# A change to a kernel

A Trainium2 kernel in raw Bass. Each change is traced through the code before it is run; then its result is given, and at the end why.

## The inputs

From the reference program:

~~~python
kernel_name = 'mk_adaln_ffn_d2_seqx_r8_e472f6'
~~~

The reference program's inputs, by name, type and shape:

~~~text
x: float32 [32, 128, 128]
cond_1024: float32 [32, 128]
L0_cond_gate_w: float32 [384, 4]
L0_cond_gate_b: float32 [4]
L0_cond_time_w: float32 [128, 8]
L0_cond_time_b: float32 [8]
L0_cond_ew1: float32 [4, 128, 512]
L0_cond_eb1: float32 [4, 512]
L0_cond_ew2: float32 [4, 512, 128]
L0_cond_eb2: float32 [4, 128]
L0_cond_sw1: float32 [128, 512]
L0_cond_sb1: float32 [512]
L0_cond_sw2: float32 [512, 128]
L0_cond_sb2: float32 [128]
L0_ffn_w_router: float32 [128, 8]
L0_ffn_w_gating: float32 [128, 8]
L0_ffn_w_gate: float32 [8, 128, 512]
L0_ffn_w_up: float32 [8, 128, 512]
L0_ffn_w_down: float32 [8, 512, 128]
L1_cond_W_router: float32 [8, 256]
L1_cond_router_bias: float32 [8]
L1_cond_s_w1: float32 [2, 256, 128]
L1_cond_s_w3: float32 [2, 256, 128]
L1_cond_s_w2: float32 [2, 128, 256]
L1_cond_r_w1: float32 [8, 128, 128]
L1_cond_r_w2: float32 [8, 128, 128]
L1_ffn_U1: float32 [128, 32]
L1_ffn_V1: float32 [32, 512]
L1_ffn_b1: float32 [512]
L1_ffn_U2: float32 [512, 32]
L1_ffn_V2: float32 [32, 128]
L1_ffn_b2: float32 [128]
~~~

## The kernel

This version passes the check below. Parts that the changes do not touch are left out, as marked.

~~~python
from contextlib import ExitStack
import concourse.bass as bass
from concourse import mybir
ALU = mybir.AluOpType
ACT = mybir.ActivationFunctionType
F32 = mybir.dt.float32
F32R = mybir.dt.float32r
AX = mybir.AxisListType.X
P = 128
NB = 32
NT = NB * P
BLK = 512
NBLK = NT // BLK
SEG = (0, 42, 86, 128)
LATE = NBLK - 3
LAG = 5
NH = LAG + 1
NS = 4
NG = 3
NZ = 4
NO = 2
WARM = 2
SM = {}
_at = 0
for _name, _n in [("gw", 12), ("tw", 8), ("wrx", 8), ("wrt", 8), ("rw", 16), ("gb", 4), ("tb", 8), ("rb", 8),
                  ("sb1", 4), ("sb2", 1), ("b1", 4), ("b2", 1), ("cond", 32), ("desc8", 8), ("four", 32),
                  ("tri4", 16), ("group", 19), ("m2", 1), ("slot", 76), ("tri32", 32), ("sample", 128),
                  ("ident", 128), ("ones", 128)]:
    SM[_name] = (_at, _at + _n)
    _at += _n
SMALL = _at
SOON = SM["m2"][1]
AW = 1024
BW = 1536
UP = 2048
DN = 1536
FW = 1184
BIG = 3e38
NGRP = 19
NPAIR = 4 * NGRP
FRONT = 6
UROW = 1024 + 4
DROW = 1024 + 1 + P
NR = 3
class Item:
    def __init__(self, kind, blk, ex, f, last):
        self.kind, self.blk, self.ex, self.f, self.last = kind, blk, ex, f, last
        self.cols = BLK
        self.inplace = kind in "AG" or (kind == "F" and blk >= LATE)
class Order:
    def __init__(self, sem):
        self.sem, self.at = sem, {}
    def add(self, key):
        self.at[key] = len(self.at) + 1
    def of(self, key):
        return self.sem, self.at[key]
def plan():
    items = []
    for blk in range(FRONT):
# ... lines 60 to 62 left out
    for blk in range(FRONT, NBLK):
        items += [Item("A", blk, 0, f, f == 3) for f in range(4)]
    for ex in range(8):
        for blk in range(NBLK):
            items += [Item("B", blk, ex, f, f == 3) for f in range(4)]
    def shared(blk):
        return [Item("S", blk, f // 2, f % 2, False) for f in range(4)]
    def routed(blk):
        return [Item("R", blk, e, 0, e == 7) for e in range(8)]
    def final(blk):
        return [Item("F", blk, 0, f, f == 3) for f in range(4)]
# ... lines 74 to 82 left out
def bc(ap, axis, shape):
    return ap.unsqueeze(axis).to_broadcast(shape)
def build(nc, x_d, small_d, pack_d, wa_d, wb_d, wc_d, wf_d, scr_d, wup_d, wdown_d, out_d):
    with ExitStack() as ctx:
        def sb(name, shape, dt=F32, c=None):
            return (c or ctx).enter_context(nc.sbuf_tensor(name, shape, dt))
        def sem(name):
            return ctx.enter_context(nc.semaphore(name))
        XT = sb("XT", [P, NBLK, BLK])
        XHL = sb("XHL", [P, NBLK, 2, BLK], F32R)
        XH, XL = XHL[:, :, 0, :], XHL[:, :, 1, :]
        XS = XHL[:, :, :, :].rearrange("p b a (s t) -> p (b a s t)", t=P).rearrange("p (s a t) -> p s a t", a=2, t=P)
# ... lines 95 to 97 left out
        ST = sb("ST", [P, 2, BW])
        CWB = sb("CWB", [P, 2, 4 * BLK])
        HH = sb("HH", [P, NH, BLK], F32R)
        HL = sb("HL", [P, NH, BLK], F32R)
        TMP = sb("TMP", [P, 2, BLK])
        CB = sb("CB", [P, 2, BLK])
        LR = sb("LR", [P, NB, 16])
        TP = sb("TP", [P, NB, 8])
# ... lines 106 to 109 left out
        WP = sb("WP", [P, NPAIR])
# ... lines 111 to 121 left out
        GX = sb("GX", [P, NR, 4, 2, P], F32R, actx)
        AC = sb("AC", [P, NB + 4, P], F32, actx)
        WAS = sb("WAS", [P, 2, 2, 512], F32R, actx)
        GWU = sb("GWU", [P, NR, UROW], F32R, actx)
        GWD = sb("GWD", [P, NR, DROW], F32R, actx)
        WM = sb("WM", [P, 2, BLK], F32, actx)
        actx.close()
        Hf = sb("Hf", [P, NS, BLK])
        FOLD = sb("FOLD", [P, 12, 32])
        WBH1 = sb("WBH1", [P, BW], F32R)
        WBL1 = sb("WBL1", [P, BW], F32R)
        WCH = sb("WCH", [P, UP], F32R)
        WCL = sb("WCL", [P, UP], F32R)
        V2H = sb("V2H", [P, P], F32R)
        Sg = sb("Sg", [P, NG, BLK])
        WD = sb("WD", [P, 12, 4, 32], F32R)
        V1H = sb("V1H", [P, BLK], F32R)
        V1L = sb("V1L", [P, BLK], F32R)
        U2S = sb("U2S", [P, 4, 4, 32], F32R)
        V2L = sb("V2L", [P, P], F32R)
        PH = sb("PH", [P, BLK], F32R)
        PS = sb("PS", [P, 2, BLK], F32R)
        QS = sb("QS", [P, BLK], F32R)
        ps = [ctx.enter_context(nc.psum_tensor(f"ps{i}", [P, BLK], F32)) for i in range(8)]
        WBH, WBL = [WBH0, WBH1], [WBL0, WBL1]
        zb, ob, ab = ps[0:NZ], ps[NZ:NZ + NO], ps[NZ + NO:8]
        def S(name):
            return sm[:, SM[name][0]:SM[name][1]]
        def col(name, i=0):
            a = SM[name][0] + i
            return sm[:, a:a + 1]
        f_x = [sem(f"f_x{i}") for i in range(NBLK)]
        f_sm, f_sm2, f_pack = sem("f_sm"), sem("f_sm2"), sem("f_pack")
        f_st = [sem("f_st0"), sem("f_st1")]
        f_wa = [sem(f"f_wa{i}") for i in range(5)]
        f_scr = [[sem(f"f_scr{i}{g}") for g in range(2)] for i in range(2)]
# ... lines 158 to 167 left out
        s_small = sem("s_small")
# ... lines 169 to 174 left out
        s_w_hi, s_w_lo, s_u2 = sem("s_w_hi"), sem("s_w_lo"), sem("s_u2")
        s_fold, s_wd = sem("s_fold"), sem("s_wd")
# ... lines 177 to 179 left out
        s_fin, s_acc = sem("s_fin"), sem("s_acc")
# ... lines 181 to 186 left out
        for k, it in enumerate(items):
# ... lines 188 to 190 left out
        for n, it in enumerate(real):
            it.n = n
        pos = {(it.kind, it.blk, it.ex, it.f): it for it in real}
        def done(kind, blk, ex, f):
            return pos[kind, blk, ex, f].k + LAG
# ... lines 196 to 200 left out
        def when(times, after=0):
            return {t + after: b for b, t in enumerate(times)}
# ... lines 203 to 239 left out
        split_v1, stack_u2, split_v2 = c0 + 9, c0 + 10, c0 + 11
        fold, folded = c0 + 13, c0 + 14
# ... lines 242 to 252 left out
        for it in real:
# ... lines 254 to 273 left out
        def hidden(it):
            if it.kind in "AGF":
                return s_act, it.n + 1
            return (s_gated, n_gated[it.n]) if it.kind == "R" else (s_prod, n_prod[it.n])
        def hidden_place(it):
            return zb[it.z[0] % NZ][:, :] if it.inplace else Hf[:, it.n % NS, :]
        def z_free(z):
            it, j = z_users[z]
            if it.kind == "R":
                return s_gated, n_gated[it.n]
            if it.inplace:
                return lo[it.n]
            return (s_act, it.n + 1) if j == 0 else (s_prod, n_prod[it.n])
        def sg_free(it):
            n = it.n - NG
            while n >= 0:
                if real[n].kind in "BS":
                    return hidden(real[n])
                n -= NG
            return None
        units = {}
        for it in real:
# ... lines 296 to 302 left out
        def o_free(u):
            return (s_fin, u + 1) if u < n_units_ab else (s_ps, u - n_units_ab + 1)
        t_of = {}
        for it in real:
            if it.kind in "GB" and it.last:
                t_of[it.kind, it.blk, it.ex] = len(t_of)
        def acc_done(t):
            return s_acc, 4 * (t + 1) if t < NGRP else 3 * NGRP + t + 1
        def acc_a(b):
            return acc_done(NGRP - 1) if b < FRONT else (s_fin, pos["A", b, 0, 3].u + 1)
        ab_of, ab_done = {}, Order(s_ab)
        small = Order(s_small)
        ph = Order(s_ph)
        w_hi, w_lo = Order(s_w_hi), Order(s_w_lo)
        scr_slots = {}
        for k in range(slots):
# ... lines 319 to 360 left out
            if k in last_mm:
                ab_of["y", last_mm[k]] = len(ab_of)
                small.add(("y", last_mm[k]))
            if k in add_y:
                ab_done.add(("y", add_y[k]))
            if LAG <= k < len(items) + LAG and items[k - LAG] and items[k - LAG].kind == "F":
                if items[k - LAG].new and items[k - LAG].blk < NBLK - 1:
                    ab_of["Q", items[k - LAG].blk] = len(ab_of)
            if k in split_wb:
                w_hi.add(("B",) + split_wb[k])
                w_lo.add(("B",) + split_wb[k])
            if k in split_wc:
                w_hi.add(("C",) + split_wc[k])
                w_lo.add(("C",) + split_wc[k])
            if k == split_v1:
                w_hi.add("v1")
                w_lo.add("v1")
            if k == split_v2:
                w_hi.add("v2")
                w_lo.add("v2")
        ab_user = {i: key for key, i in ab_of.items()}
        def ab_bank(key):
            return ab[ab_of[key] % 2]
        def ab_free(key):
            user = ab_user[ab_of[key] - 2]
            if user == "pick":
                user = "B", "turn", 1
            if user[:2] == ("A", "half"):
                user = "A", 4 * user[2] + 3
            return ab_done.of(user)
        def q_bank(b):
            if b == NBLK - 1:
                return ob[(pos["R", b, 7, 0].u + 1) % NO]
            return ab_bank(("Q", b))
        def pick_place(g):
            v = lambda a: a.rearrange("p (t e) -> p t e", e=8)
            if g:
                return [v(ab_bank("pick")[:, i * 128:i * 128 + 128]) for i in range(3)]
            return v(q2[:, 0:128]), v(q2[:, 128:256]), v(q3[:, 128:256])
        def ph_free(key):
            before = [k for k, v in ph.at.items() if v == ph.at[key] - 1]
            if not before:
                return None
            return (s_ps, before[0][1] + 1) if before[0][0] == "P" else ab_done.of(before[0])
        st_fills = [[], []]
        for k in sorted([*fill_b, *fill_c]):
            if k in fill_b:
                st_fills[fill_b[k] % 2].append(("B", fill_b[k]))
            else:
                st_fills[fill_c[k] % 2].append(("C", fill_c[k]))
        st_count = {key: i + 1 for fills in st_fills for i, key in enumerate(fills)}
        for key in st_fills[1]:
            st_count[key] += 1
        def st_split(key):
            if key[0] == "B":
                return w_lo.of(("B", key[1], 2))
            return [w_lo.of(("C", 0, 512)), w_lo.of(("C", 1, 512)), small.of("fold"), w_lo.of("v2")][key[1]]
        last_a = pos["A", NBLK - 1, 0, 3].n + 1
        load_x = {pos["G", g - NR, 0, 3].k + 1: g for g in range(NR, NGRP)}
        load_d = {pos["G", g - NR, 0, 3].k + LAG + 1: g for g in range(NR, NGRP)}
        gate_slots = {}
        for b in range(NBLK):
            for ex in range(8):
                free = pos["R", b - 1, ex, 0].k if b else done("B", 4 * (ex // 4) + 3, 7, 3)
                gate_slots.setdefault(max(scr_slots["B", b // 4], free) + 1, []).append((b, ex))
        def gate_place(ex):
            return CWB[:, ex // 4, (ex % 4) * BLK:(ex % 4) * BLK + BLK]
        stage_a = [ST[:, 0, 0:AW], ST[:, 1, 0:AW], CWB[:, 0, 0:AW], CWB[:, 0, AW:2 * AW], CWB[:, 1, 0:AW]]
        def tokens(it, part):
            if it.kind == "G":
                return GX[:, it.blk % NR, :, part, :]
            return XS[:, 4 * it.blk:4 * it.blk + 4, part, :] if it.kind == "A" else XHL[:, it.blk, part, :]
        def up_weights(it, j):
            if it.kind in "AG":
                a = it.f * P
                wh, wl = expert_weights(0 if it.kind == "A" else it.blk % NR + 1, 0)
                return wh[:, a:a + P], wl[:, a:a + P]
            if it.kind == "B":
                a = j * 512 + it.f * P
                return WBH[it.ex % 2][:, a:a + P], WBL[it.ex % 2][:, a:a + P]
            a = it.ex * 512 + j * 256 + it.f * P if it.kind == "S" else 1024 + it.ex * P
            return WCH[:, a:a + P], WCL[:, a:a + P]
        def down_weights(it):
            if it.kind in "AG":
                a = it.f * P
                wh, wl = expert_weights(0 if it.kind == "A" else it.blk % NR + 1, 1)
                return wh[:, a:a + P], wl[:, a:a + P]
            a = 1024 + it.f * P
            return WBH[it.ex % 2][:, a:a + P], WBL[it.ex % 2][:, a:a + P]
        def expert_weights(i, h):
            if i == 0:
                return WAS[:, h, 0, :], WAS[:, h, 1, :]
            w = (GWD if h else GWU)[:, (i - 1) % NR, :]
            return w[:, 0:512], w[:, 512:1024]
        def biases(g):
            return GWU[:, g % NR, 1024:UROW].bitcast(F32)
        def result_bias(g):
            return GWD[:, g % NR, 1024:1025].bitcast(F32)
        def result_mask(g):
            return GWD[:, g % NR, 1025:DROW].bitcast(F32)
        def block_sums(b):
            return AC[:, 4 * b:4 * b + 4, :].rearrange("p s t -> p (s t)")
        def low_weights(it):
            i = 2 * it.ex + it.f if it.kind == "S" else 4 + it.ex
            return (WD[:, i, :, :] if it.kind in "SR" else U2S[:, it.f, :, :]).rearrange("p r c -> p (r c)")
        def sync_program(e):
            e.dma_start(XT[:, 0, :], x_d[:, 0:BLK]).then_inc(f_x[0], 16)
            e.dma_start(stage_a[0][:, 0:512], wa_d[:, 0:512]).then_inc(f_wa[0], 16)
            e.dma_start(sm[:, 0:SOON], small_d[:, 0:SOON]).then_inc(f_sm, 16)
            e.dma_start(stage_a[0][:, 512:AW], wa_d[:, 512:AW]).then_inc(f_wa[1], 16)
            for b in range(1, NBLK):
                e.dma_start(XT[:, b, :], x_d[:, b * BLK:(b + 1) * BLK]).then_inc(f_x[b], 16)
            e.dma_start(stage_a[1], wa_d[:, AW:2 * AW]).then_inc(f_st[1], 16)
            for i in range(2, 5):
                e.dma_start(stage_a[i], wa_d[:, i * AW:(i + 1) * AW]).then_inc(f_wa[i], 16)
# ... lines 476 to 479 left out
            for k in range(slots):
# ... lines 481 to 527 left out
                if k in load_d:
                    g = load_d[k]
                    e.wait_ge(s_fin, pos["G", g - NR, 0, 3].u + 1)
                    load_down(e, g, found[g])
                if k in fill_b:
                    ex = fill_b[k]
                    slot = ex % 2
                    if ex > 1:
                        i = st_fills[slot].index(("B", ex))
                        e.wait_ge(*st_split(st_fills[slot][i - 1]))
                        if st_fills[slot][i - 1] == ("C", 3):
                            e.wait_ge(*small.of("fold"))
                    elif ex == 1:
                        e.wait_ge(s_wa_lo, 3)
                    else:
                        e.wait_ge(s_wa_lo, 1)
                        e.wait_ge(s_wa0_lo, 1)
                    e.dma_start(ST[:, slot, :], wb_d[ex]).then_inc(f_st[slot], 16)
                if k in turned_b:
                    g = turned_b[k]
                    e.wait_ge(*ab_done.of(("B", "turn", g)))
                    e.dma_start(scr_d[1, g], q3[:, 0:P]).then_inc(f_scr[1][g], 16)
                if k in fill_c:
                    i = fill_c[k]
                    slot = i % 2
                    j = st_fills[slot].index(("C", i))
                    e.wait_ge(*st_split(st_fills[slot][j - 1]))
                    if i < 2:
                        e.dma_start(ST[:, slot, 0:1024], wc_d[:, i * 1024:i * 1024 + 1024]).then_inc(f_st[slot], 16)
                    elif i == 2:
                        e.dma_start(ST[:, slot, 0:DN], wc_d[:, UP:UP + DN]).then_inc(f_st[slot], 16)
                    else:
                        e.dma_start(ST[:, slot, 0:FW], wf_d).then_inc(f_st[slot], 16)
                if k in add_y:
                    b = add_y[k]
                    e.wait_ge(*ab_done.of(("y", b)))
                    e.dma_start(out_d[:, b * BLK:b * BLK + BLK], CB[:, b % 2, :]).then_inc(f_out[b], 16)
                if LAG <= k < len(items) + LAG and items[k - LAG]:
                    it = items[k - LAG]
# ... lines 567 to 573 left out
        def indices(engine, g, a, b, most):
            _, v = nc.values_load_multi_w_load_instructions(
                index[0:1, g, a:b], engines=(engine,), min_val=0, max_val=most,
                skip_runtime_bounds_check_because="the table counts 32 samples and 4 experts and is clamped")
            return v
        def sources(g):
            return indices(mybir.EngineType.SP, g, 0, 4, NB - 1) + indices(mybir.EngineType.SP, g, 4, 5, 3)
        def load_tokens(e, g, v):
            for j in range(4):
                e.dma_start(GX[:, g % NR, j, :, :].bitcast(F32).rearrange("p a t -> p (a t)"),
                            XS[:, bass.ds(v[j], 1), :, :].bitcast(F32).rearrange("p s a t -> p (s a t)")).then_inc(
                                f_gx[g % NR], 16)
        def load_up(e, g, v):
            e.dma_start(GWU[:, g % NR, :].bitcast(F32),
                        wup_d[bass.ds(v[4], 1)].rearrange("x p n -> (x p) n")).then_inc(f_gu[g % NR], 16)
        def load_down(e, g, v):
            e.dma_start(GWD[:, g % NR, :].bitcast(F32),
                        wdown_d[bass.ds(v[4], 1)].rearrange("x p n -> (x p) n")).then_inc(f_gd[g % NR], 16)
        def tensor_program(e):
# ... lines 593 to 596 left out
            for k in range(slots):
                if k == 10:
# ... lines 599 to 601 left out
                    for i in range(3):
                        mm = e.matmul(bk[0:NB, 0:4], Gs[:, i, :], Wseg[:, i, :], start=i == 0, stop=i == 2)
                    mm.then_inc(s_small, 1)
                    e.wait_ge(f_sm2, 16)
                    e.wait_ge(s_gp, 1)
                    e.matmul(ab_bank("t")[:, 0:256], S("ones"), q0[:, 0:256], start=True, stop=True).then_inc(
                        s_small, 1)
                if k == 14:
# ... lines 610 to 612 left out
                    e.matmul(bk[0:NB, 260:264], S("ones")[0:NB, 0:NB], small4[0:NB, 3, :], start=True,
                             stop=True).then_inc(s_small, 1)
                if k == 17:
                    bk = ab_bank("t")
# ... lines 617 to 621 left out
                    for x in range(4):
                        mm = e.matmul(bk[:, 264 + NPAIR:264 + 2 * NPAIR], S("ones")[0:NB, :], pairs[0:NB, 1, x, :],
                                      start=x == 0, stop=x == 3)
                    mm.then_inc(s_small, 1)
                if k in route_a:
                    for b in route_a[k]:
# ... lines 628 to 631 left out
                        for t in range(4):
                            c = (4 * (b % 4) + t) * 16
                            mm = e.matmul(bk[:, c:c + 16], AC[:, 4 * b + t, :], S("rw"), start=True, stop=True)
                        mm.then_inc(s_small, 1)
                if k in turn_a:
                    g = turn_a[k]
                    e.wait_ge(*ab_free(("A", "turn", g)))
                    e.wait_ge(s_q4, 1 + g)
                    e.transpose(ab_bank(("A", "turn", g))[:, 0:P], q4[:, :], S("ident")).then_inc(s_small, 1)
                if k in route_b:
                    b = route_b[k]
# ... lines 643 to 645 left out
                    for t in range(4):
                        mm = e.matmul(bk[:, t * 8:t * 8 + 8], XT[:, b, t * P:t * P + P], S("wrx"), start=True,
                                      stop=True)
                    mm.then_inc(s_small, 1)
                if k in turn_b:
                    g = turn_b[k]
                    e.wait_ge(*ab_free(("B", "turn", g)))
                    e.wait_ge(s_q4, 3 + g)
                    e.transpose(ab_bank(("B", "turn", g))[:, 0:P], q4[:, :], S("ident")).then_inc(s_small, 1)
                if k == fold:
                    bk = ab_bank("fold")
                    e.wait_ge(*ab_free("fold"))
                    e.wait_ge(f_st[0], 16 * st_count["C", 2])
                    e.wait_ge(f_st[1], 16 * st_count["C", 3])
                    for i in range(12):
                        mm = e.matmul(bk[:, i * 32:i * 32 + 32], ST[:, 0, i * P:i * P + P], ST[:, 1, 0:32],
                                      start=True, stop=True)
                    mm.then_inc(s_small, 1)
                if k in last_mm:
                    b = last_mm[k]
                    bk = ab_bank(("y", b))
                    e.wait_ge(*ab_free(("y", b)))
                    e.wait_ge(*ab_done.of(("Q", b)))
                    e.matmul(bk[:, :], V2H[:, :], QS[:, :], start=True, stop=False)
                    e.matmul(bk[:, :], V2L[:, :], QS[:, :], start=False, stop=True).then_inc(s_small, 1)
                if k < len(items) and items[k]:
                    up(e, items[k])
                if LAG <= k < len(items) + LAG and items[k - LAG]:
                    down(e, items[k - LAG])
        def up(e, it):
            for j, z in enumerate(it.z):
                if z >= NZ:
                    e.wait_ge(*z_free(z - NZ))
                elif z == NZ - 1:
                    e.wait_ge(s_warm, 1)
                if it.kind == "F":
                    if it.f == 0:
                        e.wait_ge(s_ps, it.blk + 1)
                    e.matmul(zb[z % NZ][:, :], V1H[:, it.f * P:it.f * P + P], PS[:, it.blk % 2, :], start=True,
                             stop=False)
                    e.matmul(zb[z % NZ][:, :], V1L[:, it.f * P:it.f * P + P], PS[:, it.blk % 2, :], start=False,
                             stop=True).then_inc(s_z, 1)
                    continue
                o = zb[z % NZ][:, :]
                if it.kind in "AG":
                    o = o.rearrange("p (s t) -> p s t", t=P)
                wh, wl = up_weights(it, j)
                fresh = it.f == 0 and j == 0 and it.ex == 0
                if it.kind == "A" and it.blk == 0 and it.f == 0:
                    e.wait_ge(s_wa_hi, 1)
                if it.kind == "G" and it.f == 0:
                    e.wait_ge(f_gx[it.blk % NR], 64 * (it.blk // NR + 1))
                    e.wait_ge(f_gu[it.blk % NR], 16 * (it.blk // NR + 1))
                if it.kind == "B" and it.blk == 0 and it.f == 0:
                    e.wait_ge(*w_hi.of(("B", it.ex, j)))
                if it.kind == "S" and it.blk == 0 and fresh:
                    e.wait_ge(*w_lo.of("v2"))
                if fresh and it.kind == "A":
                    e.wait_ge(s_x_hi, it.blk + 1)
                if fresh and it.kind == "B":
                    e.wait_ge(s_a_hi, it.blk + 1)
                if fresh and it.kind == "S":
                    e.wait_ge(s_b_hi, it.blk + 1)
                e.matmul(o, wh, tokens(it, 0), start=True, stop=False)
                if it.kind == "A" and it.blk == 0 and it.f == 0:
                    e.wait_ge(s_wa0_lo, 1)
                if it.kind == "B" and it.blk == 0 and it.f == 0:
                    e.wait_ge(*w_lo.of(("B", it.ex, j)))
                e.matmul(o, wl, tokens(it, 0), start=False, stop=False)
                if fresh and it.kind == "A":
                    if it.blk == 0:
                        e.wait_ge(s_x_lo0, 1)
                    else:
                        e.wait_ge(s_x_lo, it.blk)
                if fresh and it.kind == "B":
                    e.wait_ge(s_a_lo, it.blk + 1)
                if fresh and it.kind == "S":
                    e.wait_ge(s_b_lo, it.blk + 1)
                e.matmul(o, wh, tokens(it, 1), start=False, stop=True).then_inc(s_z, 1)
        def down(e, it):
            hs, n = it.n % NH, it.cols
            if it.kind in "SRF":
# ... lines 728 to 732 left out
                elif it.new:
                    e.wait_ge(*o_free(it.u - NO))
                    e.wait_ge(s_wd, 4)
                w = low_weights(it)
                e.wait_ge(*hi[it.n])
                e.matmul(bk[:, :], w, HH[:, hs, :], start=it.new, stop=False)
                e.wait_ge(*lo[it.n])
                e.matmul(bk[:, :], w, HL[:, hs, :], start=False, stop=it.last).then_inc(s_down, 1)
                return
            bk = ob[it.u % NO]
# ... lines 743 to 749 left out
            if it.kind == "B" and it.blk == 0 and it.f == 0:
                e.wait_ge(*w_hi.of(("B", it.ex, 2)))
            e.wait_ge(*hi[it.n])
            e.matmul(bk[:, 0:n], wh, HH[:, hs, 0:n], start=it.new, stop=False)
            if it.kind == "A" and it.blk == 0 and it.f == 0:
                e.wait_ge(s_wa_lo, 1)
            if it.kind == "B" and it.blk == 0 and it.f == 0:
                e.wait_ge(*w_lo.of(("B", it.ex, 2)))
            e.matmul(bk[:, 0:n], wl, HH[:, hs, 0:n], start=False, stop=False)
            e.wait_ge(*lo[it.n])
            e.matmul(bk[:, 0:n], wh, HL[:, hs, 0:n], start=False, stop=it.last).then_inc(s_down, 1)
        def scalar_program(e):
            e.wait_ge(s_zero, 1)
# ... lines 763 to 769 left out
            for k in range(slots):
# ... lines 771 to 808 left out
                if k < len(items) and items[k]:
# ... lines 810 to 824 left out
                    elif it.kind == "R":
                        e.activation(zb[z % NZ][:, :], zb[z % NZ][:, :], ACT.Gelu).then_inc(s_act, 1)
                    else:
                        if sg_free(it):
                            e.wait_ge(*sg_free(it))
                        e.activation(Sg[:, it.n % NG, :], zb[z % NZ][:, :], ACT.Silu).then_inc(s_act, 1)
                if 1 <= k <= len(items) and items[k - 1] and items[k - 1].hi_act:
                    it = items[k - 1]
# ... lines 833 to 842 left out
        def xs(b):
            return XT[:, b, :].rearrange("p (s t) -> p s t", t=P)
        def vector_program(e):
            n_chain = [0]
            def link(i):
                n_chain[0] += 1
                i.then_inc(s_chain, 1)
            def after():
                e.wait_ge(s_chain, n_chain[0])
            def gates(k):
# ... lines 853 to 893 left out
                if k == 10:
                    e.wait_ge(*small.of("gl"))
                    link(e.tensor_tensor(mod.rearrange("p a b -> p (a b)"), bk[0:NB, 4:12], S("tb")[0:NB, :], ALU.add))
                    link(e.tensor_tensor(logit, bk[0:NB, 0:4], S("gb")[0:NB, :], ALU.add))
# ... lines 898 to 900 left out
                if k == 10:
# ... lines 902 to 905 left out
                    after()
                    e.tensor_scalar(diff, shifted, one(0), None, ALU.subtract).then_inc(s_ein, 1)
                if k == 12:
                    e.wait_ge(s_exp, 1)
# ... lines 910 to 949 left out
                if k == 15:
                    more = pairs[0:NB, 0, 0, 0:32].rearrange("p (e j) -> p e j", j=8)
                    upto = bk[0:NB, 64:80].rearrange("p (e j) -> p e j", j=4)
                    e.wait_ge(*small.of("sort"))
                    link(e.tensor_tensor(more, bc(bj[0:NB, 260:264], 2, [NB, 4, 8]),
                                         S("four")[0:NB, :].rearrange("p (e j) -> p e j", j=8), ALU.is_gt))
# ... lines 956 to 988 left out
                if k == 18:
                    table = bj[0:1, 264:264 + NPAIR].rearrange("p (g s) -> p g s", s=4)
                    e.wait_ge(*small.of("table"))
                    after()
                    link(e.tensor_scalar(index[0:1, :, 0:4], table, float(NB), float(NB - 1), ALU.add, ALU.min))
# ... lines 994 to 1002 left out
            def soft(g, k):
# ... lines 1004 to 1010 left out
                if k == 0:
# ... lines 1012 to 1014 left out
                    after()
                    e.tensor_tensor(u, v, bc(ra, 3, s4), ALU.subtract).then_inc(s_ein, 1)
                if k == 2:
                    e.wait_ge(s_exp, 2 + g)
# ... lines 1019 to 1029 left out
                if k == 5:
# ... lines 1031 to 1035 left out
                    if g:
                        e.wait_ge(*small.of(("A", "turn", 0)))
                    e.tensor_tensor(q4[:, :].rearrange("p (e t) -> p t e", e=8), c, bc(r2[:, 0:16], 2, [P, 16, 8]),
                                    ALU.mult).then_inc(s_q4, 1)
                if k == 10:
                    e.wait_ge(*small.of(("A", "turn", g)))
                    e.tensor_copy(q3[:, 0:P], ab_bank(("A", "turn", g))[:, 0:P]).then_inc(s_ab, 1)
            def choose(g, k):
# ... lines 1044 to 1091 left out
                if k == 7:
# ... lines 1093 to 1099 left out
                    after()
                    e.wait_ge(*small.of(("B", "turn", 0) if g else ("A", "turn", 1)))
                    e.tensor_tensor(q4[:, :].rearrange("p (e t) -> p t e", e=8), sel, both, ALU.mult).then_inc(s_q4, 1)
                if k == 9:
                    e.wait_ge(*small.of(("B", "turn", g)))
                    e.tensor_copy(q3[:, 0:P], ab_bank(("B", "turn", g))[:, 0:P]).then_inc(s_ab, 1)
            def finish(it):
# ... lines 1107 to 1133 left out
            e.wait_ge(s_x_hi, 1)
            e.tensor_tensor(XS[:, 0:4, 1, :], xs(0), XS[:, 0:4, 0, :].bitcast(F32), ALU.subtract).then_inc(s_x_lo0, 1)
            e.wait_ge(s_wa_hi, 1)
            wh, wl = expert_weights(0, 0)
            e.tensor_tensor(wl, stage_a[0][:, 0:512], wh.bitcast(F32), ALU.subtract).then_inc(s_wa0_lo, 1)
            e.wait_ge(f_x[1], 16)
            e.tensor_copy(XS[:, 4:8, 0, :], xs(1)).then_inc(s_x_hi, 1)
            for k in range(slots):
                gates(k)
                if k in split_a:
                    b = split_a[k]
                    e.wait_ge(s_a_hi, b + 1)
                    e.tensor_tensor(XL[:, b, :], block_sums(b), XH[:, b, :].bitcast(F32), ALU.subtract).then_inc(
                        s_a_lo, 1)
                if k in logit_a:
                    g = logit_a[k]
                    e.wait_ge(*small.of(("A", 4 * g + 3)))
                    e.tensor_copy(LR[:, 16 * g:16 * g + 16, :], ab_bank(("A", "half", g))[:, 0:256].rearrange(
                        "p (t e) -> p t e", e=16)).then_inc(s_ab, 1)
# ... lines 1153 to 1156 left out
                if k in logit_b:
                    b = logit_b[k]
                    e.wait_ge(*small.of(("B", b)))
                    e.tensor_tensor(LR[:, 4 * b:4 * b + 4, 0:8], ab_bank(("B", b))[:, 0:32].rearrange(
                        "p (t e) -> p t e", e=8), TP[:, 4 * b:4 * b + 4, :], ALU.add).then_inc(s_ab, 1)
                if k in pick_at:
                    choose(*pick_at[k])
                if k in split_b:
                    b = split_b[k]
                    e.wait_ge(s_b_hi, b + 1)
                    e.tensor_tensor(XL[:, b, :], XT[:, b, :], XH[:, b, :].bitcast(F32), ALU.subtract).then_inc(
                        s_b_lo, 1)
                if k in split_wb:
                    ex, j = split_wb[k]
                    c = slice(j * 512, j * 512 + 512)
                    e.wait_ge(f_st[ex % 2], 16 * st_count["B", ex])
                    if ex >= 2:
                        e.wait_ge(s_down, pos["B", NBLK - 1, ex - 2, 3].n + 1)
                    elif ex == 1:
                        e.wait_ge(s_a_lo, NBLK)
                        e.wait_ge(*small.of(("A", NBLK - 1)))
                    e.tensor_copy(WBH[ex % 2][:, c], ST[:, ex % 2, c]).then_inc(s_w_hi, 1)
                if k in split_wc:
                    i, a = split_wc[k]
                    o = i * 1024 + a
                    e.wait_ge(f_st[i], 16 * st_count["C", i])
                    e.wait_ge(s_down, last_a)
                    e.tensor_copy(WCH[:, o:o + 512], ST[:, i, a:a + 512]).then_inc(s_w_hi, 1)
                if k == split_v1:
                    e.wait_ge(f_st[1], 16 * st_count["C", 3])
                    e.tensor_copy(V1H[:, :], ST[:, 1, 32:544]).then_inc(s_w_hi, 1)
                if k == folded:
                    bk = ab_bank("fold")
                    e.wait_ge(*small.of("fold"))
                    e.tensor_scalar(FOLD[:, 0:4, :], bk[:, 0:128].rearrange("p (i c) -> p i c", c=32), 0.125, None,
                                    ALU.mult).then_inc(s_fold, 1)
                    e.tensor_scalar(FOLD[:, 4:12, :], bk[:, 128:384].rearrange("p (i c) -> p i c", c=32), 0.25, None,
                                    ALU.mult).then_inc(s_ab, 1)
                if k == split_v2:
                    e.tensor_copy(V2H[:, :], ST[:, 1, 1056:1184]).then_inc(s_w_hi, 1)
                if k in low_rank:
                    b = low_rank[k]
                    e.wait_ge(*ph.of(("P", b)))
                    if b >= 2:
                        e.wait_ge(s_z, pos["F", b - 2, 0, 3].z[0] + 1)
                    e.scalar_tensor_tensor(out=PS[:, b % 2, :], in0=PH[:, :].bitcast(F32), scalar=col("m2"),
                                           in1=ob[pos["R", b, 7, 0].u % NO][:, :], op0=ALU.mult,
                                           op1=ALU.add).then_inc(s_ps, 1)
                if k in read_q:
                    b = read_q[k]
                    e.wait_ge(*ph.of(("Q", b)))
                    if b:
                        e.wait_ge(*small.of(("y", b - 1)))
                    e.scalar_tensor_tensor(out=QS[:, :], in0=PH[:, :].bitcast(F32), scalar=col("m2"),
                                           in1=q_bank(b)[:, :], op0=ALU.mult, op1=ALU.add).then_inc(s_ab, 1)
                if k in add_y:
                    b = add_y[k]
                    e.wait_ge(*small.of(("y", b)))
                    if b >= 2:
                        e.wait_ge(f_out[b - 2], 16)
                    e.scalar_tensor_tensor(out=CB[:, b % 2, :], in0=ab_bank(("y", b))[:, :], scalar=col("b2"),
                                           in1=XT[:, b, :], op0=ALU.add, op1=ALU.add).then_inc(s_ab, 1)
                if k < len(items) and items[k] and items[k].kind in "BS":
# ... lines 1220 to 1223 left out
                    e.wait_ge(*lo[it.n - NS])
                    e.tensor_tensor(Hf[:, it.n % NS, :], zb[z % NZ][:, :], Sg[:, it.n % NG, :], ALU.mult).then_inc(
                        s_prod, 1)
                if k < len(items) and items[k] and items[k].kind == "R":
# ... lines 1228 to 1233 left out
                if 1 <= k <= len(items) and items[k - 1]:
# ... lines 1235 to 1241 left out
                    if not it.lo_pool:
                        e.wait_ge(*hi[it.n])
                        e.tensor_tensor(l, f, h.bitcast(F32), ALU.subtract).then_inc(s_lo_dve, 1)
                if LAG <= k < len(items) + LAG and items[k - LAG]:
                    it = items[k - LAG]
                    if it.last and it.kind in "AGB" and not (it.kind == "A" and it.blk < FRONT):
                        finish(it)
        def gpsimd_program(e):
            e.memset(AC[:, 4 * FRONT:NB + 4, :], 0.0).then_inc(s_zero, 1)
            e.wait_ge(s_wa_hi, 2)
            wh, wl = expert_weights(0, 1)
            e.tensor_tensor(wl, stage_a[0][:, 512:AW], wh.bitcast(F32), ALU.subtract).then_inc(s_wa_lo, 1)
            e.wait_ge(s_x_hi, 2)
            e.tensor_tensor(XS[:, 4:8, 1, :], xs(1), XS[:, 4:8, 0, :].bitcast(F32), ALU.subtract).then_inc(s_x_lo, 1)
            for k in range(slots):
                if k in split_wa:
                    i, h = split_wa[k]
                    c = slice(h * 512, h * 512 + 512)
                    wh, wl = expert_weights(i, h)
                    e.wait_ge(f_st[1] if i == 1 else f_wa[i], 16)
                    if i > NR:
                        e.wait_ge(f_wex[0], 96)
                    e.tensor_copy(wh, stage_a[i][:, c]).then_inc(s_wa_hi, 1)
                    e.wait_ge(s_wa_hi, 2 * i + h + 1)
                    e.tensor_tensor(wl, stage_a[i][:, c], wh.bitcast(F32), ALU.subtract).then_inc(s_wa_lo, 1)
                if k in split_x:
                    b = split_x[k]
# ... lines 1269 to 1271 left out
                    e.tensor_tensor(XS[:, 4 * b:4 * b + 4, 1, :], xs(b), XS[:, 4 * b:4 * b + 4, 0, :].bitcast(F32),
                                    ALU.subtract).then_inc(s_x_lo, 1)
                if k in split_wb:
                    ex, j = split_wb[k]
                    c = slice(j * 512, j * 512 + 512)
                    e.wait_ge(*w_hi.of(("B", ex, j)))
                    e.tensor_tensor(WBL[ex % 2][:, c], ST[:, ex % 2, c], WBH[ex % 2][:, c].bitcast(F32),
                                    ALU.subtract).then_inc(s_w_lo, 1)
                if k in split_wc:
                    i, a = split_wc[k]
                    o = i * 1024 + a
                    e.wait_ge(*w_hi.of(("C", i, a)))
                    e.tensor_tensor(WCL[:, o:o + 512], ST[:, i, a:a + 512], WCH[:, o:o + 512].bitcast(F32),
                                    ALU.subtract).then_inc(s_w_lo, 1)
                if k == split_v1:
                    e.wait_ge(*w_hi.of("v1"))
                    e.tensor_tensor(V1L[:, :], ST[:, 1, 32:544], V1H[:, :].bitcast(F32), ALU.subtract).then_inc(
                        s_w_lo, 1)
                if k == stack_u2:
                    u2 = ST[:, 1, 544:1056].rearrange("p (f r c) -> p f r c", f=4, r=4)
                    for r in (0, 2):
                        e.tensor_copy(U2S[:, :, r, :], u2[:, :, r, :]).then_inc(s_u2, 1)
                    e.wait_ge(s_u2, 2)
                    for r in (1, 3):
                        e.tensor_tensor(U2S[:, :, r, :], u2[:, :, r, :], U2S[:, :, r - 1, :].bitcast(F32),
                                        ALU.subtract)
                if k == folded + 1:
                    e.wait_ge(s_fold, 1)
                    e.wait_ge(*ab_done.of("fold"))
                    for r in (0, 2):
                        e.tensor_copy(WD[:, :, r, :], FOLD[:, :, :]).then_inc(s_wd, 1)
                    e.wait_ge(s_wd, 2)
                    for r in (1, 3):
                        e.tensor_tensor(WD[:, :, r, :], FOLD[:, :, :], WD[:, :, r - 1, :].bitcast(F32),
                                        ALU.subtract).then_inc(s_wd, 1)
                if k == split_v2:
                    e.wait_ge(*w_hi.of("v2"))
                    e.tensor_tensor(V2L[:, :], ST[:, 1, 1056:1184], V2H[:, :].bitcast(F32), ALU.subtract).then_inc(
                        s_w_lo, 1)
                if LAG <= k < len(items) + LAG and items[k - LAG] and items[k - LAG].kind == "G" and items[k - LAG].f == 1:
                    g = items[k - LAG].blk
                    shape = [P, 4, P]
                    if g == 0:
                        e.wait_ge(*ab_done.of("gl"))
                    if g >= 2:
                        e.wait_ge(s_fin, pos["G", g - 2, 0, 3].u + 1)
                    e.wait_ge(f_gd[g % NR], 16 * (g // NR + 1))
                    e.tensor_tensor(WM[:, g % 2, :].rearrange("p (s t) -> p s t", t=P), bc(result_mask(g), 1, shape),
                                    bc(WP[:, 4 * g:4 * g + 4], 2, shape), ALU.mult).then_inc(s_wm, 1)
                    v = indices(mybir.EngineType.Pool, g, 5, 9, NB + 3)
                if 1 <= k <= len(items) and items[k - 1] and items[k - 1].lo_pool:
                    it = items[k - 1]
                    e.wait_ge(*hi[it.n])
                    e.tensor_tensor(HL[:, it.n % NH, :], Hf[:, it.n % NS, :], HH[:, it.n % NH, :].bitcast(F32),
                                    ALU.subtract).then_inc(s_lo_pool, 1)
                if LAG <= k < len(items) + LAG and items[k - LAG]:
                    it = items[k - LAG]
# ... lines 1329 to 1344 left out
        def _(e):
            sync_program(e)
        @block.tensor
        def _(e):
            tensor_program(e)
        @block.scalar
        def _(e):
            scalar_program(e)
        @block.vector
        def _(e):
            vector_program(e)
        @block.gpsimd
        def _(e):
            gpsimd_program(e)
def kernel(**inputs):
# ... lines 1360 to 1365 left out
    def rows(w):
        return w.reshape(-1, P, w.shape[-1]).transpose(1, 0, 2).reshape(P, -1)
    def cols(v):
        return v.reshape(-1, P).T
    def every(v):
        return np.broadcast_to(v.reshape(1, -1), (P, v.size))
    x = a["x"][:, perm, :].reshape(NT, P).T
    part = np.arange(P)[:, None] // 32
    wr = a["L1_cond_W_router"]
    small = {
        "gw": rows(a["L0_cond_gate_w"]), "tw": a["L0_cond_time_w"], "wrx": wr[:, :P].T, "wrt": wr[:, P:].T,
        "rw": np.concatenate([a["L0_ffn_w_router"], a["L0_ffn_w_gating"]], 1),
        "gb": every(a["L0_cond_gate_b"]), "tb": every(a["L0_cond_time_b"]), "rb": every(a["L1_cond_router_bias"]),
        "sb1": cols(a["L0_cond_sb1"]),
        "sb2": cols(a["L0_cond_sb2"]), "b1": cols(a["L1_ffn_b1"]), "b2": cols(a["L1_ffn_b2"]),
        "cond": a["cond_1024"].T,
        "desc8": every(np.arange(8, 0, -1, dtype=f32)), "tri4": every(np.tril(np.ones((4, 4), f32))),
        "four": every(np.tile(np.arange(0, 32, 4, dtype=f32), 4)), "group": every(np.arange(NGRP, dtype=f32)),
        "slot": every(np.arange(1, NPAIR + 1, dtype=f32)), "tri32": np.pad(np.triu(np.ones((NB, NB), f32)), [(0, P - NB), (0, 0)]),
        "sample": np.repeat(np.arange(P, dtype=f32)[:, None] - NB, P, 1),
        "m2": -(part // 2).astype(f32),
        "ident": np.eye(P, dtype=f32), "ones": np.ones((P, P), f32),
    }
    small = np.concatenate([small[n] for n in SM], 1)
    mask = np.ones((4, P), f32)
    mask[1, SEG[2]:] = 0
    mask[2, :SEG[1]] = 0
    pack = np.stack([np.concatenate([cols(a["L0_cond_eb1"][e]), cols(a["L0_cond_eb2"][e]), every(mask[e])], 1)
                     for e in range(4)])
    wa = [a["L0_cond_sw1"], rows(a["L0_cond_sw2"])]
    for e in range(4):
        wa += [a["L0_cond_ew1"][e], rows(a["L0_cond_ew2"][e])]
    wb = np.stack([np.concatenate([a["L0_ffn_w_gate"][e], a["L0_ffn_w_up"][e], rows(a["L0_ffn_w_down"][e])], 1)
# ... lines 1399 to 1404 left out
    u2 = rows(np.tile(a["L1_ffn_U2"], (1, 4)))
    wf = [a["L1_ffn_U1"], np.tile(a["L1_ffn_V1"], (4, 1)), u2, np.tile(a["L1_ffn_V2"], (4, 1))]
    nc = bacc.Bacc("TRN2", target_bir_lowering=False, num_devices=1)
    arrays, args = {}, []
    for name, v in [("x", x), ("small", small), ("pack", pack), ("wa", np.concatenate(wa, 1)), ("wb", wb),
# ... lines 1410 to 1412 left out
        args.append(nc.dram_tensor(f"in_{name}_dram", v.shape, mybir.dt.from_np(v.dtype), kind="ExternalInput").ap())
    args.append(nc.dram_tensor("scratch", (2, 2, P, P), F32, kind="Internal").ap())
    args.append(nc.dram_tensor("expert_up", (4, P, UROW), F32, kind="Internal").ap())
    args.append(nc.dram_tensor("expert_down", (4, P, DROW), F32, kind="Internal").ap())
    args.append(nc.dram_tensor("out_0_dram", (P, NT), F32, kind="ExternalOutput").ap())
# ... lines 1418 to 1423 left out
~~~

## The check

Each version is built for the chip and then run in the instruction-level simulator with its race detector on. The run must end, and the outputs must be finite and agree with the reference within bounds. A version can fail by a data race, a semaphore race, a deadlock, NaN or inf, wrong values, a read of memory that it has not written, or a refusal by the build. The simulator fills memory that was never written with NaN and refuses most reads of bytes that still belong to an earlier tile.

## Change 1, to the kernel above

~~~diff
--- before.py
+++ after.py
@@ -42,6 +42,7 @@
 UROW = 1024 + 4
 DROW = 1024 + 1 + P
 NR = 3
+LOW = slice(64, 96)
 class Item:
     def __init__(self, kind, blk, ex, f, last):
         self.kind, self.blk, self.ex, self.f, self.last = kind, blk, ex, f, last
@@ -132,13 +133,11 @@
         WBL1 = sb("WBL1", [P, BW], F32R)
         WCH = sb("WCH", [P, UP], F32R)
         WCL = sb("WCL", [P, UP], F32R)
-        V2H = sb("V2H", [P, P], F32R)
+        V2S = sb("V2S", [P, P], F32R)
         Sg = sb("Sg", [P, NG, BLK])
         WD = sb("WD", [P, 12, 4, 32], F32R)
-        V1H = sb("V1H", [P, BLK], F32R)
-        V1L = sb("V1L", [P, BLK], F32R)
+        V1S = sb("V1S", [P, BLK], F32R)
         U2S = sb("U2S", [P, 4, 4, 32], F32R)
-        V2L = sb("V2L", [P, P], F32R)
         PH = sb("PH", [P, BLK], F32R)
         PS = sb("PS", [P, 2, BLK], F32R)
         QS = sb("QS", [P, BLK], F32R)
@@ -374,10 +373,8 @@
                 w_lo.add(("C",) + split_wc[k])
             if k == split_v1:
                 w_hi.add("v1")
-                w_lo.add("v1")
             if k == split_v2:
                 w_hi.add("v2")
-                w_lo.add("v2")
         ab_user = {i: key for key, i in ab_of.items()}
         def ab_bank(key):
             return ab[ab_of[key] % 2]
@@ -414,7 +411,7 @@
         def st_split(key):
             if key[0] == "B":
                 return w_lo.of(("B", key[1], 2))
-            return [w_lo.of(("C", 0, 512)), w_lo.of(("C", 1, 512)), small.of("fold"), w_lo.of("v2")][key[1]]
+            return [w_lo.of(("C", 0, 512)), w_lo.of(("C", 1, 512)), small.of("fold"), w_hi.of("v2")][key[1]]
         last_a = pos["A", NBLK - 1, 0, 3].n + 1
         load_x = {pos["G", g - NR, 0, 3].k + 1: g for g in range(NR, NGRP)}
         load_d = {pos["G", g - NR, 0, 3].k + LAG + 1: g for g in range(NR, NGRP)}
@@ -537,6 +534,7 @@
                         e.wait_ge(*st_split(st_fills[slot][i - 1]))
                         if st_fills[slot][i - 1] == ("C", 3):
                             e.wait_ge(*small.of("fold"))
+                            e.wait_ge(s_u2, 4)
                     elif ex == 1:
                         e.wait_ge(s_wa_lo, 3)
                     else:
@@ -666,8 +664,7 @@
                     bk = ab_bank(("y", b))
                     e.wait_ge(*ab_free(("y", b)))
                     e.wait_ge(*ab_done.of(("Q", b)))
-                    e.matmul(bk[:, :], V2H[:, :], QS[:, :], start=True, stop=False)
-                    e.matmul(bk[:, :], V2L[:, :], QS[:, :], start=False, stop=True).then_inc(s_small, 1)
+                    e.matmul(bk[:, :], V2S[:, :], QS[:, :], start=True, stop=True).then_inc(s_small, 1)
                 if k < len(items) and items[k]:
                     up(e, items[k])
                 if LAG <= k < len(items) + LAG and items[k - LAG]:
@@ -681,9 +678,7 @@
                 if it.kind == "F":
                     if it.f == 0:
                         e.wait_ge(s_ps, it.blk + 1)
-                    e.matmul(zb[z % NZ][:, :], V1H[:, it.f * P:it.f * P + P], PS[:, it.blk % 2, :], start=True,
-                             stop=False)
-                    e.matmul(zb[z % NZ][:, :], V1L[:, it.f * P:it.f * P + P], PS[:, it.blk % 2, :], start=False,
+                    e.matmul(zb[z % NZ][:, :], V1S[:, it.f * P:it.f * P + P], PS[:, it.blk % 2, :], start=True,
                              stop=True).then_inc(s_z, 1)
                     continue
                 o = zb[z % NZ][:, :]
@@ -699,7 +694,8 @@
                 if it.kind == "B" and it.blk == 0 and it.f == 0:
                     e.wait_ge(*w_hi.of(("B", it.ex, j)))
                 if it.kind == "S" and it.blk == 0 and fresh:
-                    e.wait_ge(*w_lo.of("v2"))
+                    e.wait_ge(*w_hi.of("v2"))
+                    e.wait_ge(s_u2, 4)
                 if fresh and it.kind == "A":
                     e.wait_ge(s_x_hi, it.blk + 1)
                 if fresh and it.kind == "B":
@@ -1184,7 +1180,10 @@
                     e.tensor_copy(WCH[:, o:o + 512], ST[:, i, a:a + 512]).then_inc(s_w_hi, 1)
                 if k == split_v1:
                     e.wait_ge(f_st[1], 16 * st_count["C", 3])
-                    e.tensor_copy(V1H[:, :], ST[:, 1, 32:544]).then_inc(s_w_hi, 1)
+                    link(e.tensor_copy(V1S[:, :], ST[:, 1, 32:544]))
+                    after()
+                    e.tensor_tensor(V1S[LOW, :], ST[LOW, 1, 32:544], V1S[LOW, :].bitcast(F32), ALU.subtract).then_inc(
+                        s_w_hi, 1)
                 if k == folded:
                     bk = ab_bank("fold")
                     e.wait_ge(*small.of("fold"))
@@ -1193,7 +1192,10 @@
                     e.tensor_scalar(FOLD[:, 4:12, :], bk[:, 128:384].rearrange("p (i c) -> p i c", c=32), 0.25, None,
                                     ALU.mult).then_inc(s_ab, 1)
                 if k == split_v2:
-                    e.tensor_copy(V2H[:, :], ST[:, 1, 1056:1184]).then_inc(s_w_hi, 1)
+                    link(e.tensor_copy(V2S[:, :], ST[:, 1, 1056:1184]))
+                    after()
+                    e.tensor_tensor(V2S[LOW, :], ST[LOW, 1, 1056:1184], V2S[LOW, :].bitcast(F32),
+                                    ALU.subtract).then_inc(s_w_hi, 1)
                 if k in low_rank:
                     b = low_rank[k]
                     e.wait_ge(*ph.of(("P", b)))
@@ -1283,31 +1285,22 @@
                     e.wait_ge(*w_hi.of(("C", i, a)))
                     e.tensor_tensor(WCL[:, o:o + 512], ST[:, i, a:a + 512], WCH[:, o:o + 512].bitcast(F32),
                                     ALU.subtract).then_inc(s_w_lo, 1)
-                if k == split_v1:
-                    e.wait_ge(*w_hi.of("v1"))
-                    e.tensor_tensor(V1L[:, :], ST[:, 1, 32:544], V1H[:, :].bitcast(F32), ALU.subtract).then_inc(
-                        s_w_lo, 1)
                 if k == stack_u2:
                     u2 = ST[:, 1, 544:1056].rearrange("p (f r c) -> p f r c", f=4, r=4)
-                    for r in (0, 2):
+                    e.wait_ge(f_st[1], 16 * st_count["C", 3])
+                    for r in range(3):
                         e.tensor_copy(U2S[:, :, r, :], u2[:, :, r, :]).then_inc(s_u2, 1)
-                    e.wait_ge(s_u2, 2)
-                    for r in (1, 3):
-                        e.tensor_tensor(U2S[:, :, r, :], u2[:, :, r, :], U2S[:, :, r - 1, :].bitcast(F32),
-                                        ALU.subtract)
+                    e.wait_ge(s_u2, 1)
+                    e.tensor_tensor(U2S[:, :, 3, :], u2[:, :, 3, :], U2S[:, :, 0, :].bitcast(F32),
+                                    ALU.subtract).then_inc(s_u2, 1)
                 if k == folded + 1:
                     e.wait_ge(s_fold, 1)
                     e.wait_ge(*ab_done.of("fold"))
-                    for r in (0, 2):
+                    for r in range(3):
                         e.tensor_copy(WD[:, :, r, :], FOLD[:, :, :]).then_inc(s_wd, 1)
-                    e.wait_ge(s_wd, 2)
-                    for r in (1, 3):
-                        e.tensor_tensor(WD[:, :, r, :], FOLD[:, :, :], WD[:, :, r - 1, :].bitcast(F32),
-                                        ALU.subtract).then_inc(s_wd, 1)
-                if k == split_v2:
-                    e.wait_ge(*w_hi.of("v2"))
-                    e.tensor_tensor(V2L[:, :], ST[:, 1, 1056:1184], V2H[:, :].bitcast(F32), ALU.subtract).then_inc(
-                        s_w_lo, 1)
+                    e.wait_ge(s_wd, 1)
+                    e.tensor_tensor(WD[:, :, 3, :], FOLD[:, :, :], WD[:, :, 0, :].bitcast(F32),
+                                    ALU.subtract).then_inc(s_wd, 1)
                 if LAG <= k < len(items) + LAG and items[k - LAG] and items[k - LAG].kind == "G" and items[k - LAG].f == 1:
                     g = items[k - LAG].blk
                     shape = [P, 4, P]
@@ -1383,7 +1376,7 @@
         "four": every(np.tile(np.arange(0, 32, 4, dtype=f32), 4)), "group": every(np.arange(NGRP, dtype=f32)),
         "slot": every(np.arange(1, NPAIR + 1, dtype=f32)), "tri32": np.pad(np.triu(np.ones((NB, NB), f32)), [(0, P - NB), (0, 0)]),
         "sample": np.repeat(np.arange(P, dtype=f32)[:, None] - NB, P, 1),
-        "m2": -(part // 2).astype(f32),
+        "m2": -(part == 1).astype(f32),
         "ident": np.eye(P, dtype=f32), "ones": np.ones((P, P), f32),
     }
     small = np.concatenate([small[n] for n in SM], 1)
~~~

### Trace

1. Hunks in order, without judgement.
 - `LOW = slice(64, 96)` is new.
 - `V2H`/`V2L` become `V2S`, `V1H`/`V1L` become `V1S`. Tensors allocated after them move.
 - `w_lo` loses "v1" and "v2"; `st_split(("C",3))` uses `w_hi.of("v2")`.
 - Sync's B fill after C3 adds `wait_ge(s_u2, 4)`.
 - Tensor: `last_mm` and F `up` issue one matmul each; the first S waits on `w_hi` v2 and `s_u2` 4.
 - Vector: each of `V1S`, `V2S` is a linked copy, `after()`, and a subtract on `LOW`.
 - Pool: v1/v2 subtracts go; `U2S` and `WD` get copies at r = 0, 1, 2 and a residual at r = 3; new `f_st[1]` wait.
 - Host: `m2` is -1 only on partitions 32..63.

2. Does the algebra still give V^T U^T h? The matmul with `low_weights` writes four 32-partition groups. New groups: 0, 1, 2 hold p = Uh^T h, and group 3 holds q = Ul^T h. `PS = PH * m2 + bank`, written as F32R: group 0 is round(p), group 1 is p - round(p), group 2 is round(p), group 3 is round(q). `V1S` holds Vh in groups 0, 1, 3 and V - Vh in group 2 (64..95). The sum is Vh·hi(p) + Vh·lo(p) + Vl·hi(p) + Vh·q. Missing are Vl·lo(p) and Vl·q, both second order. The old layout had p, q, p, q with `m2` -1 on the upper half. The new one loses nothing of first order.

3. The same for the second stage: `QS` uses the same `col("m2")`, `U2S` has the same r layout and `V2S` the same `LOW`. `wf` tiles V1 and V2 four times by rows and `u2` four times by columns, so group contents match. The `WD` groups all come from `FOLD`. The write of `PH` is in left-out scalar lines; the printed passing reads use all of `PH[:, :]`. `-(part == 1).astype(f32)` casts before it negates and stays [128,1].

4. Is the in-place subtract legal and ordered? `link(copy V1S)` increments `s_chain`; `after()` waits for `n_chain[0]`, which counts every linked instruction of this engine, this one included. So the subtract reads finished bytes. The Trainium skill says the DRAIN does not make such a same-engine read safe and a semaphore does; the semaphore is there. Both SBUF inputs start at partition 64, the same quadrant, so the two-quadrant hang case does not arise. Input and output elements coincide exactly. Output is F32R, as the matmul needs; 512 and 128 columns match the ST slices 32:544 and 1056:1184.

5. Counts of `s_w_hi`: one increment for v1 (the subtract), one for v2, as before. The copies go to `s_chain`. `Order` adds v1, then v2 in slot order c0+9, c0+11, and Vector issues them so. Counts of `s_w_lo`: two `add` calls gone, two Pool increments gone. Later `("B", ex, j)` keys shift down together with the real increments.

6. `s_u2`: three copies give 3, the residual gives 4. The wait for 1 before the residual needs copy r=0, the first issued. The residual reads only r=0. Each Q7 core takes its own partitions in instruction order, and the increment needs all eight cores, so a later copy cannot supply the first count before r=0 is done. `s_wd` is the same: 3 + 1 = 4 against `e.wait_ge(s_wd, 4)` in `down`. Nothing is short.

7. Does Pool read `ST[:, 1, 544:1056]` before C3 lands? The old ordering came from the removed wait on `w_hi` v1. The new `e.wait_ge(f_st[1], 16 * st_count["C", 3])` replaces it. `st_count` for slot 1 includes the extra stage_a[1] load. The next fill on that semaphore needs `s_u2` 4, so it cannot contribute to this count. Closed.

8. When may ST slot 1 be refilled after C3? Its readers are: V1 copy and subtract, V2 copy and subtract (Vector), u2 reads (Pool), fold (`ST[:, 1, 0:32]`, tensor). `w_hi.of("v2")` covers the four Vector reads, `s_u2 >= 4` the Pool reads, `small.of("fold")` the fold. All three are waited on by sync.

9. The first S used to wait for `w_lo` v2, which also stood for all `WCL` writes. Does that still hold? Now `w_hi` v2 covers `WCH`, `V1S`, `V2S`. `WCL` is written by Pool in `split_wc`, before `stack_u2` in Pool's stream if its slots are no later than c0+10. The `split_wc` slots are left out, but the C3 fill waits on `w_lo.of(("C", 1, 512))` and Pool waits for C3 at `stack_u2`. So that piece precedes it, or the kernel would block. The counting wait at (C,1,512) also covers earlier keys, among them the C0 pieces if listed in the natural order. `s_u2` 4 then follows a Pool wait on C3, whose issue followed that `w_lo` count. The chain is Pool write, `s_w_lo`, sync, C3 DMA, `f_st[1]`, Pool, `s_u2`, tensor. It does not even rest on Pool queue order.

10. `U2S` readers are F `down`, and `V1S`/`V2S` readers are F `up` and `last_mm`, on tensor after the first S. F needs `PS`, which needs R results, so S comes first in the stream. All four r groups are finished by `s_u2` 4.

11. Moved memory. Buffers after `actx.close()` reuse phase-A space. In order from `Hf`: 8192, FOLD to 9728, WBH1/WBL1 to 22016, WCH/WCL to 38400, V2S to 38912, Sg to 45056, WD to 51200, V1S to 53248. `U2S` moves from 55296 to 53248, `PH` from 57856 to 55296, PS and QS follow, ending at 63488 instead of 66048. Space shrinks by 2560 B. If GX heads the region, 53248 lies in `GWD` (51264..65100); other actx tensors may stand in left-out lines. Could Pool write `U2S` while `GWD` or `AC` is read? Vector's `split_wc` waits `s_down >= last_a`, the last A down on tensor, and its ex = 1 split waits `s_a_lo` NBLK and small A NBLK-1. Pool waits `w_hi` of C in `split_wc` before `stack_u2`, so tensor reads and Vector's earlier `finish` reads are behind it. `PH` is written only from S/R/F results, later still.

12. Deadlock check: Pool's new wait needs C3, issued by sync after `w_lo` (C,1,512), already given by Pool. Sync's `s_u2` wait needs only Pool's c0+10 work, earlier than the removed c0+11 work it used to need. `folded + 1` still waits `s_fold` and `ab_done` fold. The single matmuls have `start=True, stop=True`, one `s_z` or `s_small` increment each as before.

13. Weighing: no fault stands. The riskiest new access is the first S reading `WCL` and later `U2S` without a `w_lo` v2 wait; `e.wait_ge(s_u2, 4)` after Pool's `f_st[1]` wait closes it. The remaining doubt is in left-out slot lists and the tolerance for the dropped second-order terms. The forecast is a pass.

Verdict before the run: it passes the check (chance of passing: 90 in 100).

### Result

The version passed the check.

## Why change 1 passed

A near version failed with a data race:

~~~text
RaceCondition: Serialization hazard (Pool instruction with Q7 core 4 reading SBUF partitions 64-79 then Pool instruction with Q7 core 0 reading SBUF partitions 64-79): the earlier instruction is Pool instruction #171 and engine Pool is only synchronized with Pool instructions through #170 when the current instruction issues; two Q7 cores both reading, or both writing, the same 16 SBUF partitions at the same time can corrupt data and hang the Pool engine (seen on trn2 hardware). Make the Pool engine wait for the earlier instruction's completion before it issues the current one.
Earlier instruction:
[cut]
~~~

From that version to this one (the hunks that bear on the fault; 4 others are left out):

~~~diff
--- before.py
+++ after.py
@@ -1181,5 +1181,8 @@
                 if k == split_v1:
                     e.wait_ge(f_st[1], 16 * st_count["C", 3])
-                    e.tensor_copy(V1S[:, :], ST[:, 1, 32:544]).then_inc(s_w_hi, 1)
+                    link(e.tensor_copy(V1S[:, :], ST[:, 1, 32:544]))
+                    after()
+                    e.tensor_tensor(V1S[LOW, :], ST[LOW, 1, 32:544], V1S[LOW, :].bitcast(F32), ALU.subtract).then_inc(
+                        s_w_hi, 1)
                 if k == folded:
                     bk = ab_bank("fold")
@@ -1190,5 +1193,8 @@
                                     ALU.mult).then_inc(s_ab, 1)
                 if k == split_v2:
-                    e.tensor_copy(V2S[:, :], ST[:, 1, 1056:1184]).then_inc(s_w_hi, 1)
+                    link(e.tensor_copy(V2S[:, :], ST[:, 1, 1056:1184]))
+                    after()
+                    e.tensor_tensor(V2S[LOW, :], ST[LOW, 1, 1056:1184], V2S[LOW, :].bitcast(F32),
+                                    ALU.subtract).then_inc(s_w_hi, 1)
                 if k in low_rank:
                     b = low_rank[k]
@@ -1280,14 +1286,12 @@
                     e.tensor_tensor(WCL[:, o:o + 512], ST[:, i, a:a + 512], WCH[:, o:o + 512].bitcast(F32),
                                     ALU.subtract).then_inc(s_w_lo, 1)
-                if k == split_v1:
-                    e.wait_ge(*w_hi.of("v1"))
-                    e.tensor_tensor(V1S[LOW, :], ST[LOW, 1, 32:544], V1S[LOW, :].bitcast(F32), ALU.subtract).then_inc(
-                        s_w_lo, 1)
                 if k == stack_u2:
                     u2 = ST[:, 1, 544:1056].rearrange("p (f r c) -> p f r c", f=4, r=4)
+                    e.wait_ge(f_st[1], 16 * st_count["C", 3])
                     for r in range(3):
                         e.tensor_copy(U2S[:, :, r, :], u2[:, :, r, :]).then_inc(s_u2, 1)
                     e.wait_ge(s_u2, 1)
-                    e.tensor_tensor(U2S[:, :, 3, :], u2[:, :, 3, :], U2S[:, :, 0, :].bitcast(F32), ALU.subtract)
+                    e.tensor_tensor(U2S[:, :, 3, :], u2[:, :, 3, :], U2S[:, :, 0, :].bitcast(F32),
+                                    ALU.subtract).then_inc(s_u2, 1)
                 if k == folded + 1:
                     e.wait_ge(s_fold, 1)
@@ -1298,8 +1302,4 @@
                     e.tensor_tensor(WD[:, :, 3, :], FOLD[:, :, :], WD[:, :, 0, :].bitcast(F32),
                                     ALU.subtract).then_inc(s_wd, 1)
-                if k == split_v2:
-                    e.wait_ge(*w_hi.of("v2"))
-                    e.tensor_tensor(V2S[LOW, :], ST[LOW, 1, 1056:1184], V2S[LOW, :].bitcast(F32),
-                                    ALU.subtract).then_inc(s_w_lo, 1)
                 if LAG <= k < len(items) + LAG and items[k - LAG] and items[k - LAG].kind == "G" and items[k - LAG].f == 1:
                     g = items[k - LAG].blk
~~~

The easiest place to break was the residual on `LOW`, partitions 64 to 95. By the settled rule, a Pool compute instruction counts its Q7 cores from the operand's start partition. A Pool subtract on `V1S[LOW, :]` therefore gives partitions 64-79 to core 0, while a Pool instruction over all 128 partitions gives them to core 4. The Trainium skill says consecutive Pool instructions are no barrier between cores.

The near version issued both `LOW` subtracts on Pool, waiting on `w_hi` (a Vector result) but not on Pool's preceding instruction. Its message says exactly this: core 4 reading 64-79, then core 0 reading 64-79, with Pool synchronized only through #170 while the earlier instruction is #171. The pair is not named. Likely it is one of the two `LOW` subtracts behind a full-height Pool instruction.

Here Vector does the work: `link(e.tensor_copy(V1S[:, :], ...))`, `after()`, then the subtract with `.then_inc(s_w_hi, 1)`, and the same for `V2S`. `after()` orders the in-place read, and both SBUF inputs start at partition 64, the same quadrant. The printed Pool work of this change, on `U2S` and `WD`, starts at partition 0, so each core keeps its own 16 partitions. `s_u2` 4 replaces the ordering lost with `w_lo` v2.

The trace in hindsight. The forecast was right. Step 4 decided it for the changed lines: chain wait and equal start quadrants on Vector. No step asked why `LOW` work is kept off Pool, the hazard that the near version met; step 6 says "Each Q7 core takes its own partitions", which holds because these operands start at 0.
Step 2 is false in "Missing are Vl·lo(p) and Vl·q": the old `PS` also carried q - round(q) in its last group, so Vh·lo(q) is dropped too. That is also second order, so the conclusion stands.
Byte totals in step 11 recount correctly; its GWD placement rests on left-out allocations. Step 9 leans on left-out slot lists and step 3 on left-out `PH` writes. The pass settles tolerance, deadlock and races in the simulator; the chip is not run.

To carry over. When an elementwise instruction is narrowed to a partition range that does not start at 0, check its engine.
